# A change to a kernel

A Trainium2 kernel in raw Bass. Each change is traced through the code before it is run; then its result is given, and at the end why.

## The inputs

From the reference program:

~~~python
kernel_name = 'mk_gnn_resnorm_d1_gnn_r32_455fe7'
~~~

The reference program's inputs, by name, type and shape:

~~~text
x: float32 [3125, 128]
src: int32 [53125]
dst: int32 [53125]
L0_gnn_W1: float32 [128, 256]
L0_gnn_as1: float32 [4, 64]
L0_gnn_ad1: float32 [4, 64]
L0_gnn_b1: float32 [256]
L0_gnn_s1W: float32 [128, 256]
L0_gnn_s1b: float32 [256]
L0_gnn_W2: float32 [256, 256]
L0_gnn_as2: float32 [4, 64]
L0_gnn_ad2: float32 [4, 64]
L0_gnn_b2: float32 [256]
L0_gnn_s2W: float32 [256, 256]
L0_gnn_s2b: float32 [256]
L0_gnn_W3: float32 [256, 768]
L0_gnn_as3: float32 [6, 128]
L0_gnn_ad3: float32 [6, 128]
L0_gnn_b3: float32 [128]
L0_gnn_s3W: float32 [256, 128]
L0_gnn_s3b: float32 [128]
~~~

## The kernel

This version passes the check below. Parts that the changes do not touch are left out, as marked.

~~~python
from contextlib import ExitStack
import numpy as np
import concourse.bass as bass
from concourse import mybir
F32 = mybir.dt.float32
I32 = mybir.dt.int32
ALU = mybir.AluOpType
ACT = mybir.ActivationFunctionType
AX = mybir.AxisListType
P = 128
N = 3125
NB = -(-N // P)
NP = NB * P
E = 53125
TILES = 416
TG = 104
NG4 = TILES // TG
W = 32
GT = P // W
BN = W - 1
CUTS = 544
CG = 68
# ... lines 23 to 29 left out
        self.number, self.D, self.H, self.C, self.CT, self.tiles = number, D, H, C, CT, tiles
        self.ND = D // P
        self.HC = H * C
        self.OUT = self.HC if number < 2 else C
        self.ROW = D + H
# ... lines 35 to 45 left out
def three_layers(tiles):
    layers = []
    for number, (D, H, C, CT) in enumerate(((128, 4, 64, 16), (256, 4, 64, 16), (256, 6, 128, 8))):
        layers.append(Layer(number, D, H, C, CT, tiles, list(layers)))
    return layers
LAYERS = three_layers(TILES)
LAYERS_CUT = three_layers(CUTS)
def wide(ap, axis, shape):
    return ap.unsqueeze(axis).broadcast_to(shape)
def build(nc, x, src, dst, params, out):
    ctx = ExitStack()
    with ctx:
        sems = {}
        def sem(name):
            if name not in sems:
                sems[name] = ctx.enter_context(nc.semaphore(name))
            return sems[name]
        def sb(name, shape, dt=F32):
            return ctx.enter_context(nc.sbuf_tensor(name, shape, dt))
        table = [nc.dram_tensor(f"table{l.number}", (NP, l.ROW), F32, kind="Internal").ap() for l in LAYERS]
        dtable = [nc.dram_tensor(f"dtable{l.number}", (NP, l.H), F32, kind="Internal").ap() for l in LAYERS]
        xT_d = [nc.dram_tensor(f"xT{l.number}_d", (l.D, NP), F32, kind="Internal").ap() for l in LAYERS]
# ... lines 68 to 70 left out
        acc = sb("acc", [P, 12 * NP])
        dm = sb("dm", [6, NP])
        ring = sb("ring", [P, 4224])
        edges = sb("edges", [P, 3 * CUTS])
        idx = edges[:, 0:CUTS].bitcast(I32)
        dloc = edges[:, CUTS:2 * CUTS]
        factE = edges[:, 2 * CUTS:3 * CUTS]
        islot = sb("islot", [P, 2, 16], I32)
# ... lines 79 to 94 stand in the diff
        one_t = carve([P, 2, P])
        sums_operands = carve([P, 2048])
# ... lines 97 to 118 left out
        used[0] = 0
        t1 = carve([P, 768])
        xT = carve([P, 2, 256])
        xo = carve([P, 2, 262])
# ... lines 123 to 128 stand in the diff
        red = carve([P, P])
        stats = carve([P, 6])
        moment = carve([P, 2])
        moments = carve([P, NB, 2])
        scal = carve([P, NB])
        bias = carve([P, 512])
        ps = [ctx.enter_context(nc.psum_tensor(f"ps{i}", [P, 512], F32)) for i in range(8)]
        def g_rows(l):
            t = acc[:, 8 * NP:8 * NP + 2 * l.CT * l.ROW] if l.number == 1 else ring[:, 0:2 * l.CT * l.ROW]
            return t.rearrange("p (s c) -> p s c", c=l.ROW)
        def weighted_of(l, g):
            return sums_operands[:, g % 2 * GT * l.H * W:(g % 2 + 1) * GT * l.H * W]
        def onehots_of(l, par):
            at = 2 * GT * l.H * W + par * l.CT * W
            return sums_operands[:, at:at + l.CT * W]
        def sums(l):
            return acc[:, 0:l.Q * NP].rearrange("p (q n) -> p q n", n=NP)
        wts = ring[:, 0:1792]
        def ab(l, par):
            if l.number == 2 and par == 1:
                return edges[:, 0:1536]
            at = 1792 + par * l.Q * P
            return ring[:, at:at + l.Q * P]
        def prep(k, width=512, dt=F32):
            a = ring[0:TG, k * 512:k * 512 + NG4 * (width // 4)]
            if dt is I32:
                a = a.bitcast(I32)
            return a.rearrange("p (g e) -> p g e", g=NG4)
        srcR, dstR = prep(0, dt=I32), prep(1, dt=I32)
# ... lines 158 to 165 left out
        wofs, aofs, o = [], [], tail
# ... lines 167 to 172 left out
        prod = acc[:, o:o + 768]
        assert o + 768 <= 12 * NP
        def vvec(l):
            o = (0, 12, 36)[l.number]
            return vw[:, o:o + l.ND * 2 * l.H].rearrange("p (d h) -> p d h", h=2 * l.H)
        used[0] = 8 * NP
        def cut_carve(shape, dt=F32):
            size = int(np.prod(shape[1:]))
            a = acc[0:shape[0], used[0]:used[0] + size]
            used[0] += size
            assert used[0] <= 12 * NP, used[0]
            if dt is I32:
                a = a.bitcast(I32)
# ... lines 186 to 199 left out
        boundI = cut_carve([P, 1], I32)
        listI = cut_carve([P, TILES], I32)
        numI = cut_carve([CG, NG8], I32)
        num = cut_carve([CG, NG8])
        fromT = cut_carve([CG, NG8])
        fromI = cut_carve([CG, NG8], I32)
# ... lines 206 to 208 left out
        squares = cut_carve([P, P])
        block = ctx.enter_context(nc.Block())
# ... lines 211 to 217 stand in the diff
            for name in names:
                eng.sem_inc(sem(name), CREDIT[name])
        def give_dma(eng, at, *names):
            for k, name in enumerate(names):
                eng.dma_start(spare[0:1, at + 8 * k:at + 8 * k + 8],
                              src[0:8].unsqueeze(0)).then_inc(sem(name), CREDIT[name])
        def hold(eng, name):
            eng.sem_inc(sem("held_" + name), 1)
        def chunks(eng, l, chunk):
# ... lines 227 to 229 left out
            with eng.Fori(1, half - 1) as i:
# ... lines 231 to 238 left out
        def pipeline(eng, *stages):
            lags = [lag for lag, _ in stages]
            first, end = -(-max(lags) // 2), (NB + min(lags)) // 2
            def peeled(i):
                for lag, stage in stages:
                    if 0 <= i - lag < NB:
                        stage(i - lag, (i - lag) // 2, (i - lag) % 2)
            for i in range(min(lags), 2 * first):
                peeled(i)
            with eng.Fori(first, end) as j:
                for u in range(2):
                    for lag, stage in stages:
                        par = (u - lag) % 2
                        pair = j + (u - lag - par) // 2
                        stage(2 * j + (u - lag), pair, par)
            for i in range(2 * end, NB + max(lags)):
                peeled(i)
# ... lines 256 to 260 left out
        def due(engine, CT, t):
            return [k for k, at in enumerate(STEP_SLOTS[CT][engine]) if at == t]
        def bases(eng, l, c, lag=0):
            _, values = nc.values_load_multi_w_load_instructions(
                baseI[0:1, bass.ds(c * l.CT + DVE_LAG - lag, l.CT)], engines=[eng.engine], min_val=0, max_val=N,
                skip_runtime_bounds_check_because="destinations are node numbers")
            return values
# ... lines 268 to 273 stand in the diff
        def either(eng, layers, cut):
            eng.wait_ge(sem("cut_known"), 1)
            _, (cut_needed,) = nc.values_load_multi_w_load_instructions(
                spare[0:1, 32:33], engines=[eng.engine], min_val=0, max_val=1,
                skip_runtime_bounds_check_because="the flag is 0 or 1")
            with eng.If(cut_needed > 0):
                cut(eng)
                layers(LAYERS_CUT)
            with eng.Else():
                layers(LAYERS)
# ... lines 284 to 292 left out
        def cut_pool(pool):
            pool.wait_ge(sem("vectors"), 10)
# ... lines 295 to 298 left out
            hold(pool, "pool")
            for g in range(NG8):
                pool.indirect_dma_start(out=cutR[:, g, :], out_offset=None, in_=rows_d,
                                        in_offset=bass.IndirectOffsetOnAxis(ap=fromI[:, g:g + 1], axis=0)
# ... lines 303 to 306 left out
        def cut_pe(pe):
# ... lines 308 to 312 left out
            for k, (name, rows) in enumerate((("cut_edges", cutD), ("cut_edges", cutS), ("cut_factor", cutF))):
                pe.wait_ge(sem(name), 1)
                for g in range(NG8):
                    at = ps[2 + k][:, g * CG:(g + 1) * CG] if g < NG8 - 1 else ps[5 + k][:, 0:CG]
                    nc.tensor.transpose(at, rows[:, g, :], ident[0:CG, 0:CG]).then_inc(sem("cut_turned"), 1)
# ... lines 318 to 321 left out
        def cut_v(v):
# ... lines 323 to 355 left out
            v.tensor_tensor(cutS, cutS, cutX, ALU.add).then_inc(sem("cut_edges"), 1)
# ... lines 357 to 360 left out
            link(v.tensor_scalar(cutM[:, :, 1:P], cutL[:, :, 0:P - 1], -BIG, None, ALU.mult))
            link(v.tensor_tensor(cutM[:, :, P + 1:2 * P + 1], cutD, cutD[:, :, 0:1].broadcast_to([CG, NG8, P]), ALU.not_equal))
            v.tensor_scalar(cutM[:, :, P + 1:2 * P + 1], cutM[:, :, P + 1:2 * P + 1], -BIG, None, ALU.mult).then_inc(sem("cut_masks"), 1)
            link(v.tensor_tensor(cutX, cutF, cutN, ALU.mult))
# ... lines 365 to 381 left out
            link(v.tensor_tensor(cut4[:, 3, :], cut4[:, 1, :], cut4[:, 2, :], ALU.add))
            v.tensor_scalar(cut4[:, 2:4, :], cut4[:, 2:4, :], -BIG, None, ALU.mult).then_inc(sem("cut_joins"), 1)
            v.wait_ge(sem("cut_joins"), 1)
            v.sem_inc(sem("cut_ready"), 1)
# ... lines 386 to 391 stand in the diff
                left = E - whole
                sp.dma_start(rows[:, 0:3, :], arr[0:whole].rearrange("(g p e) -> p g e", g=3, p=TG)).then_inc(sem("edges_in"), 16)
# ... lines 394 to 398 left out
            sp.dma_start(nextI[0:TG - 2, 3:4], dst[P * (3 * TG + 1):P * (TILES - 1)].rearrange("(p e) -> p e", e=P)[:, 0:1], allow_slow_non_contiguous=True).then_inc(sem("nexts_in"), 16)
            sp.dma_start(nextI[TG - 2:TG - 1, 3:4], dst[P * (TILES - 1):P * (TILES - 1) + 1].unsqueeze(0), allow_slow_non_contiguous=True).then_inc(sem("nexts_in"), 16)
# ... lines 401 to 410 stand in the diff
            for k, rows in enumerate((srcF, dstF, factR)):
                sp.dma_start(rows_d[:, k * P:(k + 1) * P].rearrange("(g p) e -> p g e", p=TG), rows).then_inc(sem("edges_out"), 16)
# ... lines 413 to 416 left out
            def load_tile_scores(l, c, pair, par):
# ... lines 418 to 421 left out
                hold(sp, "sp")
                sp.wait_ge(sem("expo_ready"), after("expo_ready", n1 - 2))
                hold(sp, "sp")
                for t in range(l.CT):
                    j = t % GT
                    sp.dma_start(bblk[j * W:(j + 1) * W, par, t * l.H:(t + 1) * l.H],
                                 dtable[l.number][bass.ds(first[t], W), :]).then_inc(sem(f"bwin{par}"), 16)
                for h in range(l.H):
                    sp.dma_start(mask[h * l.CT:(h + 1) * l.CT, par, :],
                                 masks_d[bass.ds(c * l.CT, l.CT), :]).then_inc(sem(f"mask{par}"), 16)
                sp.dma_start(joins[0:1, par, 0:l.CT], joins_d[0:1, bass.ds(c * l.CT, l.CT)]).then_inc(sem(f"mask{par}"), 16)
                sp.dma_start(arow[0:1, par, 0:l.H * (l.CT + 1)].rearrange("p (h t) -> p h t", h=l.H)[:, :, 1:l.CT + 1],
                             wide(joins_d[1:2, bass.ds(c * l.CT, l.CT)], 1, [1, l.H, l.CT])).then_inc(sem(f"mask{par}"), 16)
            def load_block(l, k, pair, par):
                sp.wait_ge(sem("skip_done"), after("skip_done", NB * l.number + k + 1 - 2))
                hold(sp, "sp")
                sp.dma_start(xT[:, par, 0:l.D].rearrange("p (d n) -> p d n", n=P),
                             xT_d[l.number].rearrange("(d p) n -> p d n", p=P)[:, :, bass.ds(k * P, P)]).then_inc(sem(f"block_in{par}"), 16)
                if l.number == 2:
                    sp.wait_ge(sem("features"), after("features", NB * 2 + k + 1 - 2))
                    hold(sp, "sp")
# ... lines 443 to 455 stand in the diff
                sp.wait_ge(sem("row_turned"), after("row_turned", k + 1 - 2))
                if last:
                    sp.wait_ge(sem("last_rows_zero"), 1)
                hold(sp, "sp")
                sp.dma_start(xo[0:rows, par, 0:P], x[bass.ds(k * P, rows), :]).then_inc(sem(f"input{par}"), 16)
# ... lines 461 to 474 stand in the diff
                        if more:
                            load_tile_scores(l, *following(c, pair, par))
# ... lines 477 to 479 left out
                    sp.dma_start(wts[:, 0:l.ND * l.HC].rearrange("p (d c) -> p d c", c=l.HC),
                                 p["W"].rearrange("(d p) c -> p d c", p=P)).then_inc(sem("wts_in"), 16)
                    sp.dma_start(wts[:, l.ND * l.HC:l.ND * (l.HC + l.OUT)].rearrange("p (d c) -> p d c", c=l.OUT),
                                 p["sW"].rearrange("(d p) c -> p d c", p=P)).then_inc(sem("wts_in"), 16)
                    for k, name in enumerate(("b", "sb")):
# ... lines 485 to 487 left out
                    if s < 2:
                        pipeline(sp, (-1, load), (2, lambda k, pair, par: store_rows(s + 1, k, pair, par)))
                    else:
                        pipeline(sp, (-1, load))
                        for half, (b0, b1) in enumerate(((0, NB // 2), (NB // 2, NB - 1))):
# ... lines 493 to 496 left out
                        sp.dma_start(out[(NB - 1) * P:N, :], sums(l)[0:N - (NB - 1) * P, 0, (NB - 1) * P:NB * P]).then_inc(sem("out"), 16)
            either(sp, layers, cut_sp)
            sp.wait_ge(sem("out"), 48)
        @block.gpsimd
        def _(pool):
            give_dma(pool, 16, "rows0", "rows1")
# ... lines 503 to 505 left out
                               pattern=[[-1, P]], channel_multiplier=1).then_inc(sem("ident"), 1)
# ... lines 507 to 512 stand in the diff
            pool.wait_ge(sem("edges_out"), 48)
            pool.wait_ge(sem("joins_made"), 1)
            pool.wait_ge(sem("masks_out"), 32)
            def layers(plan):
                for l in plan:
# ... lines 518 to 526 stand in the diff
                        T = l.tile0 + c * l.CT
                        pool.wait_ge(sem(f"rows{par}"), after(f"rows{par}", l.slot0 + 16 * l.CT * pair))
                        hold(pool, "pool")
                        pool.tensor_copy(islot[:, par, 0:l.CT], idx[:, bass.ds(c * l.CT, l.CT)]).then_inc(sem("islot"), 1)
                        pool.wait_ge(sem("islot"), n + 1)
                        for t in range(l.CT):
                            pool.wait_ge(sem("summed"), after("summed", T - 2 * l.CT + t + 1))
                            hold(pool, "pool")
                            pool.indirect_dma_start(
                                out=rows[:, par * l.CT + t, :], out_offset=None, in_=table[s],
                                in_offset=bass.IndirectOffsetOnAxis(ap=islot[:, par, t:t + 1], axis=0)
                            ).then_inc(sem(f"rows{par}"), 16)
                    chunks(pool, l, gather)
            either(pool, layers, cut_pool)
        @block.scalar
        def _(act):
            give(act, "turned_copied", "window", "row_copied", "elu")
            def rows_turned(s, k, pair, par):
                l = LAYERS[s]
# ... lines 546 to 555 stand in the diff
                    HT = l.HT
                    act.wait_ge(sem("bases_made"), 1)
                    def score_step(step, c, pair, par):
                        n = l.chunk0 + c
                        halves = l.GROUPS // 2
                        if step < halves:
# ... lines 562 to 564 left out
                            nc.scalar.activation(one_t, ps[4][:, 0:2 * P].rearrange("p (g e) -> p g e", e=P),
                                                 ACT.Copy).then_inc(sem("turned_copied"), 1)
# ... lines 567 to 575 left out
                    def window(T, t, at, par, n_chunk):
# ... lines 577 to 580 left out
                        act.wait_ge(sem("window"), after("window", 4 * T))
                        nc.scalar.activation(firstcol[0:l.H, t % 2:t % 2 + 1], z[0:l.H, 416:417], ACT.Copy).then_inc(sem("window"), 1)
                        hold(act, "act")
                        nc.scalar.activation(sums(l)[:, :, bass.ds(at + 1, W - 1)],
                                             z[:, 0:l.QW].rearrange("p (q w) -> p q w", w=W)[:, :, 1:W],
                                             ACT.Copy).then_inc(sem("window"), 1)
                        nc.scalar.activation(dm[0:l.H, bass.ds(at + 1, W - 1)], z[0:l.H, 417:417 + W - 1],
                                             ACT.Copy).then_inc(sem("window"), 1)
                        act.wait_ge(sem("window"), after("window", 4 * T + 1))
                        hold(act, "act")
                        nc.scalar.activation(dm[0:l.H, bass.ds(at, 1)], dm[0:l.H, bass.ds(at, 1)], ACT.Identity,
                                             bias=firstcol[0:l.H, t % 2:t % 2 + 1], scale=facT[0:l.H, par, t:t + 1]).then_inc(sem("window"), 1)
# ... lines 593 to 607 left out
                    hold(act, "act")
                    def copy_block(k, pair, par):
                        act.wait_ge(sem("heads_done"), after("heads_done", NB * s + k + 1 - 2))
                        hold(act, "act")
                        nc.scalar.activation(ab(l, par)[:, 0:l.Q * P].rearrange("p (q n) -> p q n", n=P),
                                             sums(l)[:, :, bass.ds(k * P, P)], ACT.Copy).then_inc(sem("sums_copied"), 1)
                    def exponentials(k, pair, par):
                        act.wait_ge(sem("preact"), after("preact", NB * s + k + 1))
                        act.wait_ge(sem("features"), after("features", NB * s + k + 1 - 2))
                        hold(act, "act")
                        nc.scalar.activation(texp[:, par, 0:l.OUT], tsum[:, par, 0:l.OUT], ACT.Exp).then_inc(sem("elu"), 1)
                    if s < 2:
                        pipeline(act, (-1, copy_block), (2, lambda k, pair, par: rows_turned(s + 1, k, pair, par)), (0, exponentials))
                    else:
                        pipeline(act, (-1, copy_block), (0, exponentials))
                        act.wait_ge(sem("variances"), 1)
                        nc.scalar.activation(scal, scal, ACT.Sqrt).then_inc(sem("deviations"), 1)
            either(act, layers, cut_act)
        @block.tensor
        def _(pe):
            give(pe, "turned", "turned_used", "summed", "heads_done", "skip_done", "row_scored", "row_turned")
# ... lines 629 to 632 left out
                    nc.tensor.transpose(ps[k][:, g * TG:(g + 1) * TG], rows[:, g, :], ident[0:TG, 0:TG]).then_inc(sem("edges_turned"), 1)
            pe.wait_ge(sem("ones"), 1)
# ... lines 635 to 641 stand in the diff
                    pe.wait_ge(sem(f"input{par}"), 16 * (pair + 1))
                else:
                    pe.wait_ge(sem("features"), after("features", NB * (s - 1) + k + 1))
                pe.wait_ge(sem("row_copied"), after("row_copied", NB * s + k + 1 - 2))
                hold(pe, "pe")
                for d in range(l.ND):
                    last = nc.tensor.transpose(ps[4 + par][:, d * P:(d + 1) * P], xo[:, par, d * P:(d + 1) * P], ident[:, :])
                last.then_inc(sem("row_turned"), 1)
            def score_rows(s, k, pair, par):
# ... lines 651 to 657 stand in the diff
                last.then_inc(sem("row_scored"), 1)
            pipeline(pe, (0, lambda k, pair, par: turn_rows(0, k, pair, par)), (1, lambda k, pair, par: score_rows(0, k, pair, par)))
            def layers(plan):
                for l in plan:
                    s, H, CT, HT = l.number, l.H, l.CT, l.HT
                    rows = g_rows(l)
                    def turn(c, par, g):
                        pe.wait_ge(sem("turned_copied"), after("turned_copied", pairs_before(l, c, g)))
# ... lines 666 to 669 left out
                    def expand(c, pair, par, g):
                        gg = l.group0 + c * l.GROUPS + g
                        if g % 2 == 0:
                            pe.wait_ge(sem("turned_copied"), after("turned_copied", pairs_before(l, c, g) + 1))
# ... lines 674 to 679 left out
                    def score_step(step, c, pair, par):
# ... lines 681 to 701 left out
                        else:
                            pe.wait_ge(sem("wT"), n + 1)
                            hold(pe, "pe")
# ... lines 705 to 707 left out
                    def chunk(c, pair, par, more):
                        for t in range(CT):
                            T = l.tile0 + c * CT + t
# ... lines 711 to 715 left out
                            pe.wait_ge(sem("window"), after("window", 4 * (T - 3)))
                            pe.wait_ge(sem("merged"), after("merged", T - 3))
                            w = weighted_of(l, g)[:, t % GT * H * W:(t % GT + 1) * H * W]
                            for d in range(l.ND):
                                nc.tensor.matmul(z[:, d * H * W:(d + 1) * H * W], lhsT=rows[:, par * CT + t, d * P:(d + 1) * P],
                                                 rhs=w, start=True, stop=True)
                            nc.tensor.matmul(z[0:H, 416:416 + W], lhsT=wE[:, par, t * H:(t + 1) * H],
                                             rhs=onehots_of(l, par)[:, t * W:(t + 1) * W], start=True, stop=True).then_inc(sem("summed"), 1)
# ... lines 724 to 726 left out
                    chunks(pe, l, chunk)
                    agg_done(pe, l)
# ... lines 729 to 734 stand in the diff
                    last.then_inc(sem("dm_turned"), 1)
                    pe.wait_ge(sem("rden"), 2 * (s + 1))
                    halves = ((0, 0, 3), (2, 3, 6)) if s == 2 else ((0, 0, 4),)
                    def head_products(k, pair, par):
                        eb = NB * s + k
                        pe.wait_ge(sem("sums_copied"), eb + 1)
                        pe.wait_ge(sem("scaled"), after("scaled", eb + 1 - 2))
                        for bank, h0, h1 in halves:
                            for h in range(h0, h1):
                                at = (h - h0) * l.C
                                for d in range(l.ND):
                                    last = nc.tensor.matmul(ps[bank + par][:, at:at + l.C],
                                                            lhsT=ab(l, par)[:, (d * H + h) * P:(d * H + h + 1) * P],
                                                            rhs=Wv[:, d, h * l.C:(h + 1) * l.C], start=d == 0, stop=d == l.ND - 1)
                        last.then_inc(sem("heads_done"), 1)
                    def skip_product(k, pair, par):
                        ins = 2 if s == 2 else 1
                        pe.wait_ge(sem(f"block_in{par}"), 16 * PAIRS[par] * s + 16 * ins * (pair + 1))
                        bank = ps[4 + par] if s == 2 else ps[2 + par]
                        for d in range(l.ND):
                            last = nc.tensor.matmul(bank[:, 0:l.OUT], lhsT=xT[:, par, d * P:(d + 1) * P], rhs=sWv[:, d, :],
                                                    start=d == 0, stop=d == l.ND - 1)
                        last.then_inc(sem("skip_done"), 1)
                    if s < 2:
                        pipeline(pe, (0, head_products), (2, lambda k, pair, par: turn_rows(s + 1, k, pair, par)),
                                 (0, skip_product), (2, lambda k, pair, par: score_rows(s + 1, k, pair, par)))
                    else:
                        pipeline(pe, (0, head_products), (0, skip_product))
            either(pe, layers, cut_pe)
        @block.vector
        def _(v):
            step = [0]
            def link(ins):
                step[0] += 1
                ins.then_inc(sem("prep_step"), 1)
# ... lines 770 to 775 stand in the diff
            link(v.memset(nextI, -1))
            v.sem_inc(sem("nexts_clear"), 1)
# ... lines 778 to 788 left out
            link(v.tensor_tensor(factR, factR, lastR, ALU.mult))
            v.tensor_scalar(factR, factR, 1.0, None, ALU.add).then_inc(sem("factors_made"), 1)
# ... lines 791 to 793 left out
            link(v.tensor_scalar(mt[:, :, P + 1:2 * P + 1], mt[:, :, P + 1:2 * P + 1], -BIG, None, ALU.mult))
            v.wait_ge(sem("last_made"), 1)
            v.tensor_scalar(mt[:, :, 1:P], lastR[:, :, 0:P - 1], -BIG, None, ALU.mult).then_inc(sem("masks_made"), 1)
# ... lines 797 to 802 left out
            v.wait_ge(sem("dstE"), 1)
            link(v.memset(baseI[:, 0:DVE_LAG], 0))
# ... lines 805 to 810 stand in the diff
            v.tensor_scalar(spare[0:1, 32:33], rows4[:, 3, 0:1], float(W), None, ALU.is_ge).then_inc(sem("cut_known"), 1)
            v.wait_ge(sem("cut_known"), 1)
            link(v.memset(rows4[:, 2, 0:1], 1.0))
            link(v.tensor_tensor(rows4[:, 2, 1:TILES], dstE[0:1, 1:TILES], rows4[:, 0, 0:TILES - 1], ALU.not_equal))
# ... lines 815 to 840 stand in the diff
                for l in plan:
                    s, H, CT, HT, C1 = l.number, l.H, l.CT, l.HT, l.CT + 1
                    rows = g_rows(l)
                    half = l.GROUPS // 2
                    steps = half + 5
# ... lines 846 to 852 stand in the diff
                    v.wait_ge(sem("bases_made"), 1)
                    def onehots(c, par, g):
                        v.tensor_tensor(onehots_of(l, par)[:, g * P:(g + 2) * P].rearrange("p (t w) -> p t w", w=W),
                                        wide(iota[:, :], 1, [P, 2 * GT, W]),
                                        wide(dloc[:, bass.ds(c * CT + g * GT, 2 * GT)], 2, [P, 2 * GT, W]),
                                        ALU.is_equal).then_inc(sem("onehots"), 1)
                    def score_step(step, c, pair, par):
# ... lines 860 to 864 left out
                        elif step == half:
                            v.wait_ge(sem("turned_used"), after("turned_used", l.group0 + (c + 1) * l.GROUPS))
                            v.wait_ge(sem(f"rows{par}"), after(f"rows{par}", l.slot0 + 16 * CT * (pair + 1)))
                            v.tensor_tensor(by_head(sc[:, 0:HT]), rows[:, par * CT:(par + 1) * CT, l.D:l.ROW].rearrange("p t h -> p h t"),
                                            ps[5][:, 0:HT].rearrange("p (t h) -> p h t", h=H), ALU.add).then_inc(sem("score_sum"), 1)
                            v.wait_ge(sem("score_sum"), n + 1)
                            v.scalar_tensor_tensor(out=scl[:, 0:HT], in0=sc[:, 0:HT], scalar=SLOPE, in1=sc[:, 0:HT],
                                                   op0=ALU.mult, op1=ALU.max).then_inc(sem("scored"), 1)
                        elif step == half + 1:
                            v.wait_ge(sem("score_turned"), n + 1)
                            v.wait_ge(sem(f"mask{par}"), l.mask0 + 16 * l.MASKS * (pair + 1))
                            v.tensor_tensor_scan(fsc[0:HT, :], mask[0:HT, par, 0:P], ps[6][0:HT, 0:P], 0.0,
                                                 ALU.add, ALU.max).then_inc(sem("forward"), 1)
                            v.wait_ge(sem("forward"), n + 1)
                            v.tensor_tensor_scan(mseg[0:HT, ::-1], mask[0:HT, par, P:0:-1], fsc[0:HT, ::-1], 0.0,
                                                 ALU.add, ALU.max).then_inc(sem("segmax"), 1)
                        elif step == half + 2:
# ... lines 882 to 885 left out
                            v.tensor_tensor_scan(urow[:, 0:H * C1], arow[:, par, 0:H * C1], qrow[:, 0:H * C1], 0.0,
                                                 ALU.add, ALU.max).then_inc(sem("chain"), 1)
                            v.wait_ge(sem("chain"), n + 1)
                            v.tensor_tensor(by_head(vrow[:, 0:HT]), with_carry(urow)[:, :, 0:CT], wide(joins[:, par, 0:CT], 1, [1, H, CT]),
                                            ALU.add).then_inc(sem("incoming"), 1)
# ... lines 891 to 894 left out
                        elif step == half + 3:
                            v.wait_ge(sem("spread"), 2 * (n + 1))
                            v.scalar_tensor_tensor(out=mrun[0:HT, :], in0=mask[0:HT, par, P + 1:2 * P + 1], scalar=ps[7][0:HT, 256:257],
                                                   in1=mseg[0:HT, :], op0=ALU.add, op1=ALU.max).then_inc(sem("run_max"), 1)
# ... lines 899 to 902 left out
                            v.tensor_tensor(by_head(fdg[0:H, 0:HT]), by_head(fac[0:H, par, 0:HT]),
                                            wide(ident[0:H, 0:H], 2, [H, H, CT]), ALU.mult).then_inc(sem("own_factor"), 1)
                            v.wait_ge(sem("own_factor"), n + 1)
                            v.tensor_reduce(facT[0:H, par, 0:CT], fdg[0:H, 0:HT].rearrange("p (h t) -> p t h", h=H),
                                            axis=AX.X, op=ALU.add).then_inc(sem("head_factor"), 1)
                        else:
                            v.wait_ge(sem("weights_turned"), n + 1)
                            v.tensor_tensor(wE[:, par, 0:HT].rearrange("p (t h) -> p t h", h=H),
                                            ps[6][:, 128:128 + HT].rearrange("p (h t) -> p t h", h=H),
                                            wide(factE[:, bass.ds(c * CT, CT)], 2, [P, CT, H]), ALU.mult).then_inc(sem("weights"), 1)
# ... lines 913 to 927 left out
                    def merge(T, t, par, at):
                        z = ps[t % 4]
                        v.wait_ge(sem("window"), after("window", 4 * T + 4))
                        v.wait_ge(sem("merged"), after("merged", T))
                        v.tensor_tensor(tmp[:, t % 2, 0:l.Q].rearrange("p (d h) -> p d h", h=H),
                                        sums(l)[:, :, bass.ds(at, 1)].rearrange("p (d h) o -> p d (h o)", h=H),
                                        wide(fac[:, par, 0:HT].rearrange("p (h t) -> p t h", h=H)[:, t, :], 1, [P, l.ND, H]),
                                        ALU.mult).then_inc(sem("kept"), 1)
                        v.wait_ge(sem("kept"), T + 1)
                        v.tensor_tensor(sums(l)[:, :, bass.ds(at, 1)].rearrange("p q o -> p (q o)"), tmp[:, t % 2, 0:l.Q],
                                        z[:, 0:l.QW].rearrange("p (q w) -> p q w", w=W)[:, :, 0], ALU.add).then_inc(sem("merged"), 1)
# ... lines 939 to 959 left out
                    v.memset(sums(l)[:, :, N:NP], 0.0).then_inc(sem("pads"), 1)
                    v.memset(dm[:, N:NP], 0.0).then_inc(sem("pads"), 1)
                    v.wait_ge(sem("pads"), 2 * (s + 1))
                    v.wait_ge(sem("wts_in"), 64 * (s + 1))
                    v.tensor_tensor(bias[:, 0:l.OUT], bias[:, 0:l.OUT], bias[:, l.OUT:2 * l.OUT], ALU.add).then_inc(sem("bias_made"), 1)
# ... lines 965 to 967 left out
                    v.tensor_scalar(r, ps[7][:, 0:NB * H], 1e-16, None, ALU.add).then_inc(sem("rden"), 1)
# ... lines 969 to 983 left out
                    def combine(k, pair, par):
                        eb = NB * s + k
                        dep = combining(k)
                        v.wait_ge(sem("elu"), after("elu", eb + 1 - 2))
                        v.wait_ge(sem("heads_done"), after("heads_done", eb + 1))
                        hold(v, "dve")
                        t = tsum[:, par, 0:l.OUT]
                        if s < 2:
                            dep(v.tensor_tensor(t1[:, 0:l.HC].rearrange("p (h c) -> p h c", c=l.C),
                                                ps[par][:, 0:l.HC].rearrange("p (h c) -> p h c", c=l.C),
                                                wide(rden[:, bass.ds(k * H, H)], 2, [P, H, l.C]), ALU.mult))
                            v.wait_ge(sem("skip_done"), after("skip_done", eb + 1))
                            v.tensor_tensor(t, t1[:, 0:l.HC], ps[2 + par][:, 0:l.OUT], ALU.add).then_inc(sem("scaled"), 1)
                        else:
                            for half in range(2):
                                last = v.tensor_tensor(t1[:, half * 384:(half + 1) * 384].rearrange("p (h c) -> p h c", c=l.C),
                                                       ps[2 * half + par][:, 0:384].rearrange("p (h c) -> p h c", c=l.C),
                                                       wide(rden[:, bass.ds(k * H + 3 * half, 3)], 2, [P, 3, l.C]), ALU.mult)
                                dep(last)
                            dep(v.tensor_reduce(red[:, :], t1[:, 0:l.HC].rearrange("p (h c) -> p c h", c=l.C), axis=AX.X, op=ALU.add))
                            v.wait_ge(sem("skip_done"), after("skip_done", eb + 1))
                            v.scalar_tensor_tensor(out=t, in0=red[:, :], scalar=1.0 / H, in1=ps[4 + par][:, 0:l.OUT],
                                                   op0=ALU.mult, op1=ALU.add).then_inc(sem("scaled"), 1)
                        v.wait_ge(sem("scaled"), after("scaled", eb + 1))
                        v.tensor_tensor(t, t, bias[:, 0:l.OUT], ALU.add).then_inc(sem("preact"), 1)
                    def activate(k, pair, par):
                        eb = NB * s + k
                        dep = activating(k)
                        v.wait_ge(sem("elu"), after("elu", eb + 1))
# ... lines 1013 to 1019 stand in the diff
                            v.wait_ge(sem(f"block_in{par}"), 16 * PAIRS[par] * s + 32 * (pair + 1))
                            dep(v.tensor_tensor(e, t, e, ALU.max))
                            dep(v.tensor_tensor(red, e, x0[:, par, :], ALU.add))
                            v.tensor_copy(y, red).then_inc(sem("kept_sum"), 1)
                            dep(v.bn_stats(stats, red))
                            hold(v, "dve")
                            dep(v.bn_aggr(moment, stats))
                            hold(v, "dve")
                            v.tensor_copy(moments[:, bass.ds(k, 1), :].rearrange("p a b -> p (a b)"), moment).then_inc(sem("features"), 1)
                    if s < 2:
                        pipeline(v, (0, combine), (1, activate), (2, lambda k, pair, par: scores_out(s + 1, k, pair, par)))
                    else:
                        pipeline(v, (0, combine), (1, activate))
                        v.wait_ge(sem("features"), after("features", 3 * NB))
                        v.wait_ge(sem("kept_sum"), NB)
                        v.tensor_scalar(scal, moments[:, :, 1], EPS, None, ALU.add).then_inc(sem("variances"), 1)
# ... lines 1036 to 1038 left out
                        for k in range(NB):
                            y = sums(l)[:, 0, k * P:(k + 1) * P]
                            last = v.tensor_scalar(y, y, moments[:, k, 0:1], scal[:, k:k + 1], ALU.subtract, ALU.mult)
                            if k in (NB // 2 - 1, NB - 2, NB - 1):
                                last.then_inc(sem("normalized"), 1)
            either(v, layers, cut_v)
def kernel(**inputs):
# ... lines 1046 to 1049 left out
    def put(name):
        a = np.ascontiguousarray(inputs[name])
        arrays["in_" + name] = a
        return nc.dram_tensor("in_" + name, a.shape, mybir.dt.from_np(a.dtype), kind="ExternalInput").ap()
# ... lines 1054 to 1062 left out
~~~

## The check

Each version is built for the chip and then run in the instruction-level simulator with its race detector on. The run must end, and the outputs must be finite and agree with the reference within bounds. A version can fail by a data race, a semaphore race, a deadlock, NaN or inf, wrong values, a read of memory that it has not written, or a refusal by the build. The simulator fills memory that was never written with NaN and refuses most reads of bytes that still belong to an earlier tile.

## Change 1, to the kernel above

~~~diff
--- before.py
+++ after.py
@@ -79,16 +79,16 @@
         baseI = sb("baseI", [1, 2 + CUTS], I32)
         ident = sb("ident", [P, P])
         iota = sb("iota", [P, W])
-        spare = sb("spare", [1, 34], I32)
+        spare = sb("spare", [1, 50], I32)
         ones = sb("ones", [1, P])
         vw = sb("vw", [P, 5 * 12])
-        arena = sb("arena", [P, 4768])
+        arena = sb("arena", [P, 4744])
         used = [0]
         def carve(shape, dt=F32):
             size = int(np.prod(shape[1:]))
             a = arena[0:shape[0], used[0]:used[0] + size]
             used[0] += size
-            assert used[0] <= 4768, used[0]
+            assert used[0] <= 4744, used[0]
             if len(shape) == 3:
                 a = a.rearrange("p (a b) -> p a b", b=shape[2])
             return a
@@ -123,6 +123,7 @@
         bo = carve([P, 2, 6])
         xoT = carve([P, 2, 256])
         tsum = carve([P, 2, 256])
+        all_scores = tsum.rearrange("p a b -> p (a b)")[:, 0:NB * 8].rearrange("p (b c) -> p b c", c=8)
         texp = carve([P, 2, 256])
         rden = carve([P, NB * 6])
         x0 = carve([P, 2, P])
@@ -211,7 +212,7 @@
         CREDIT = {"turned": 8, "turned_used": 8, "turned_copied": 8, "expo_ready": 2, "summed": 32,
                   "window": 16, "merged": 8, "row_out0": 16, "row_out1": 16, "scores_out": 2, "heads_done": 2,
                   "skip_done": 2, "row_scored": 2, "row_turned": 2, "row_copied": 2, "scaled": 2, "preact": 2, "elu": 2,
-                  "features": 2, "rows0": 16, "rows1": 16}
+                  "features": 2, "rows0": 16, "rows1": 16, "xT_out0": 16, "xT_out1": 16, "scores_kept": 2}
         def after(name, count):
             return CREDIT.get(name, 0) + count
         def give(eng, *names):
@@ -268,6 +269,11 @@
         PAIRS = (NB - NB // 2, NB // 2)
         def pairs_before(l, c, g):
             return l.group0 // 2 + c * (l.GROUPS // 2) + g // 2
+        def table0_stored(eng):
+            eng.wait_ge(sem("features_out"), 32)
+            eng.wait_ge(sem("scores_stored"), 32)
+            for par in range(2):
+                eng.wait_ge(sem(f"xT_out{par}"), after(f"xT_out{par}", 16 * PAIRS[par]))
         def agg_done(eng, l):
             eng.wait_ge(sem("window"), after("window", 4 * (l.tile0 + l.tiles)))
             eng.wait_ge(sem("merged"), after("merged", l.tile0 + l.tiles))
@@ -386,6 +392,7 @@
         @block.sync
         def _(sp):
             give_dma(sp, 0, "row_out0", "row_out1")
+            give_dma(sp, 34, "xT_out0", "xT_out1")
             sp.wait_ge(sem("pad_set"), 2)
             for rows, arr in ((srcR, src), (dstR, dst)):
                 whole = 3 * TG * P
@@ -401,10 +408,10 @@
             for l, o, a in zip(LAYERS, wofs, aofs):
                 p = params[l.number]
                 sp.dma_start(acc[:, o:o + l.ND * l.HC].rearrange("p (d c) -> p d c", c=l.HC),
-                             p["W"].rearrange("(d p) c -> p d c", p=P)).then_inc(sem("weights_in"), 16)
+                             p["W"].rearrange("(d p) c -> p d c", p=P)).then_inc(sem("weights_in" if l.number else "weights_in0"), 16)
                 for k, name in enumerate(("as", "ad")):
                     row = p[name].rearrange("h c -> (h c)").unsqueeze(0).broadcast_to([P, l.HC])
-                    sp.dma_start(acc[:, a + k * l.HC:a + (k + 1) * l.HC], row).then_inc(sem("weights_in"), 16)
+                    sp.dma_start(acc[:, a + k * l.HC:a + (k + 1) * l.HC], row).then_inc(sem("weights_in" if l.number else "weights_in0"), 16)
             sp.wait_ge(sem("src_float"), 1)
             sp.wait_ge(sem("dst_float"), 1)
             sp.wait_ge(sem("factors_made"), 1)
@@ -443,13 +450,16 @@
                     sp.dma_start(x0[:, par, :], table[0][bass.ds(k * P, P), 0:P]).then_inc(sem(f"block_in{par}"), 16)
             def store_rows(s, k, pair, par):
                 l = LAYERS[s]
-                sp.wait_ge(sem("scores_out"), after("scores_out", 2 * (NB * s + k + 1)))
+                sp.wait_ge(sem("scores_out"), after("scores_out", 2 * (NB * (s - 1) + k + 1)))
                 hold(sp, "sp")
-                at = 0 if s else l.D
-                sp.dma_start(table[s][bass.ds(k * P, P), at:l.ROW], xo[:, par, at:l.ROW]).then_inc(sem(f"row_out{par}"), 16)
+                sp.dma_start(table[s][bass.ds(k * P, P), :], xo[:, par, 0:l.ROW]).then_inc(sem(f"row_out{par}"), 16)
                 sp.dma_start(dtable[s][bass.ds(k * P, P), :], bo[:, par, 0:l.H]).then_inc(sem(f"row_out{par}"), 16)
                 sp.dma_start(xT_d[s].rearrange("(d p) n -> p d n", p=P)[:, :, bass.ds(k * P, P)],
                              xoT[:, par, 0:l.D].rearrange("p (d n) -> p d n", n=P)).then_inc(sem(f"row_out{par}"), 16)
+            def store_transposed(k, pair, par):
+                sp.wait_ge(sem("row_copied"), after("row_copied", k + 1))
+                hold(sp, "sp")
+                sp.dma_start(xT_d[0][:, bass.ds(k * P, P)], xoT[:, par, 0:P]).then_inc(sem(f"xT_out{par}"), 16)
             def load_input(k, pair, par):
                 last = isinstance(k, int) and k == NB - 1
                 rows = N - (NB - 1) * P if last else P
@@ -461,14 +471,20 @@
             sp.dma_start(table[0][0:N, 0:P], x).then_inc(sem("features_out"), 16)
             sp.wait_ge(sem("pad_rows_zero"), 1)
             sp.dma_start(table[0][N:NP, 0:P], t1[0:NP - N, 0:P]).then_inc(sem("features_out"), 16)
-            pipeline(sp, (-2, load_input), (0, lambda k, pair, par: store_rows(0, k, pair, par)))
+            pipeline(sp, (-2, load_input), (0, store_transposed))
+            sp.wait_ge(sem("scores_kept"), after("scores_kept", NB))
+            H0 = LAYERS[0].H
+            sp.dma_start(table[0][:, P:P + H0].rearrange("(b p) h -> p b h", p=P), all_scores[:, :, 0:H0]).then_inc(sem("scores_stored"), 16)
+            sp.dma_start(dtable[0].rearrange("(b p) h -> p b h", p=P), all_scores[:, :, H0:2 * H0]).then_inc(sem("scores_stored"), 16)
             def layers(plan):
                 for l in plan:
                     s = l.number
                     sp.wait_ge(sem("masks_out"), 32)
                     sp.wait_ge(sem("layer_clear"), 2 * (s + 1))
+                    if s == 0:
+                        table0_stored(sp)
                     for par in range(2):
-                        sp.wait_ge(sem(f"row_out{par}"), after(f"row_out{par}", 48 * PAIRS[par] * (s + 1)))
+                        sp.wait_ge(sem(f"row_out{par}"), after(f"row_out{par}", 48 * PAIRS[par] * s))
                     sp.wait_ge(sem("bases_made"), 1)
                     load_tile_scores(l, 0, 0, 0)
                     def chunk(c, pair, par, more):
@@ -507,6 +523,7 @@
             pool.iota(iotaI, pattern=[[1, W]], base=0, channel_multiplier=0).then_inc(sem("iota"), 1)
             pool.memset(acc[:, 0:4 * NP], 0.0).then_inc(sem("sums_zero"), 1)
             pool.memset(dm[:, :], 0.0).then_inc(sem("sums_zero"), 1)
+            pool.memset(acc[:, 4 * NP:8 * NP], 0.0).then_inc(sem("sums_zero"), 1)
             pool.wait_ge(sem("row_turned"), after("row_turned", NB - 2))
             pool.memset(xo[:, 0, 0:P], 0.0).then_inc(sem("last_rows_zero"), 1)
             pool.wait_ge(sem("idx_made"), 1)
@@ -518,9 +535,9 @@
                     s = l.number
                     rows = g_rows(l)
                     for par in range(2):
-                        pool.wait_ge(sem(f"row_out{par}"), after(f"row_out{par}", 48 * PAIRS[par] * (s + 1)))
+                        pool.wait_ge(sem(f"row_out{par}"), after(f"row_out{par}", 48 * PAIRS[par] * s))
                     if s == 0:
-                        pool.wait_ge(sem("features_out"), 32)
+                        table0_stored(pool)
                     hold(pool, "pool")
                     def gather(c, pair, par, more):
                         n = l.chunk0 + c
@@ -546,10 +563,18 @@
                 tb = NB * s + k
                 act.wait_ge(sem("row_turned"), after("row_turned", tb + 1))
                 act.wait_ge(sem("row_scored"), after("row_scored", tb + 1 - 2))
-                act.wait_ge(sem(f"row_out{par}"), after(f"row_out{par}", 48 * (PAIRS[par] * s + pair)))
+                if s == 0:
+                    act.wait_ge(sem(f"xT_out{par}"), after(f"xT_out{par}", 16 * pair))
+                else:
+                    act.wait_ge(sem(f"row_out{par}"), after(f"row_out{par}", 48 * (PAIRS[par] * (s - 1) + pair)))
                 hold(act, "act")
                 nc.scalar.activation(xoT[:, par, 0:l.D], ps[4 + par][:, 0:l.D], ACT.Copy).then_inc(sem("row_copied"), 1)
-            pipeline(act, (0, lambda k, pair, par: rows_turned(0, k, pair, par)))
+            def keep_scores(k, pair, par):
+                act.wait_ge(sem("row_scored"), after("row_scored", k + 1))
+                hold(act, "act")
+                nc.scalar.activation(all_scores[:, bass.ds(k, 1), :].rearrange("p b c -> p (b c)"), ps[6 + par][:, 0:8],
+                                     ACT.Copy).then_inc(sem("scores_kept"), 1)
+            pipeline(act, (0, lambda k, pair, par: rows_turned(0, k, pair, par)), (1, keep_scores))
             def layers(plan):
                 for l in plan:
                     s = l.number
@@ -635,7 +660,7 @@
             pe.wait_ge(sem("dstE"), 1)
             nc.tensor.matmul(ps[3][:, 0:TILES], lhsT=ones[0:1, :], rhs=dstE[0:1, :], start=True, stop=True).then_inc(sem("firsts"), 1)
             nc.tensor.matmul(ps[6][0:1, 0:TILES], lhsT=ident[:, P - 1:P], rhs=dstE, start=True, stop=True).then_inc(sem("firsts"), 1)
-            pe.wait_ge(sem("vectors"), 10)
+            pe.wait_ge(sem("vectors"), 2)
             def turn_rows(s, k, pair, par):
                 l = LAYERS[s]
                 if s == 0:
@@ -651,7 +676,10 @@
                 l = LAYERS[s]
                 tb = NB * s + k
                 pe.wait_ge(sem("row_copied"), after("row_copied", tb + 1))
-                pe.wait_ge(sem("scores_out"), after("scores_out", 2 * (tb + 1 - 2)))
+                if s == 0:
+                    pe.wait_ge(sem("scores_kept"), after("scores_kept", k + 1 - 2))
+                else:
+                    pe.wait_ge(sem("scores_out"), after("scores_out", 2 * (tb - NB + 1 - 2)))
                 for d in range(l.ND):
                     last = nc.tensor.matmul(ps[6 + par][:, 0:2 * l.H], lhsT=xoT[:, par, d * P:(d + 1) * P], rhs=vvec(l)[:, d, :],
                                             start=d == 0, stop=d == l.ND - 1)
@@ -729,6 +757,7 @@
                     pe.wait_ge(sem("wts_in"), 64 * (s + 1))
                     Wv = wts[:, 0:l.ND * l.HC].rearrange("p (d c) -> p d c", c=l.HC)
                     sWv = wts[:, l.ND * l.HC:l.ND * (l.HC + l.OUT)].rearrange("p (d c) -> p d c", c=l.OUT)
+                    pe.wait_ge(sem("vectors"), 10)
                     pe.wait_ge(sem("pads"), 2 * (s + 1))
                     for k in range(NB):
                         last = nc.tensor.transpose(ps[7][:, k * H:(k + 1) * H], dm[0:H, k * P:(k + 1) * P], ident[0:H, 0:H])
@@ -770,6 +799,17 @@
                 v.wait_ge(sem("prep_step"), step[0])
             give(v, "expo_ready", "merged", "scores_out", "scaled", "preact", "features")
             v.memset(t1[0:NP - N, 0:P], 0.0).then_inc(sem("pad_rows_zero"), 1)
+            def score_vectors(layers):
+                for l in layers:
+                    o, a = wofs[l.number], aofs[l.number]
+                    for k in range(2):
+                        for d in range(l.ND):
+                            v.tensor_tensor(prod[:, 0:l.HC], acc[:, o + d * l.HC:o + (d + 1) * l.HC],
+                                            acc[:, a + k * l.HC:a + (k + 1) * l.HC], ALU.mult).then_inc(sem("vproduct"), 1)
+                            v.wait_ge(sem("vproduct"), (0, 2, 6)[l.number] + k * l.ND + d + 1)
+                            v.tensor_reduce(vvec(l)[:, d, k * l.H:(k + 1) * l.H], prod[:, 0:l.HC].rearrange("p (h c) -> p h c", c=l.C),
+                                            axis=AX.X, op=ALU.add).then_inc(sem("vectors"), 1)
+                            v.wait_ge(sem("vectors"), (0, 2, 6)[l.number] + k * l.ND + d + 1)
             v.memset(srcR[:, 3, :], 0).then_inc(sem("pad_set"), 1)
             v.memset(dstR[:, 3, :], N).then_inc(sem("pad_set"), 1)
             v.memset(ones[:, :], 1.0).then_inc(sem("ones"), 1)
@@ -805,6 +845,8 @@
             v.tensor_copy(baseI[:, DVE_LAG:DVE_LAG + TILES], dstE[0:1, :]).then_inc(sem("bases_made"), 1)
             v.wait_ge(sem("firsts"), 2)
             link(v.tensor_tensor(dloc[:, 0:TILES], dstE, ps[3][:, 0:TILES], ALU.subtract))
+            v.wait_ge(sem("weights_in0"), 48)
+            score_vectors(LAYERS[0:1])
             link(v.tensor_copy(rows4[:, 0, :], ps[6][0:1, 0:TILES]))
             link(v.tensor_tensor(rows4[:, 2, :], rows4[:, 0, :], dstE[0:1, :], ALU.subtract))
             link(v.tensor_reduce(rows4[:, 3, 0:1], rows4[:, 2, :], axis=AX.X, op=ALU.max))
@@ -815,26 +857,16 @@
             link(v.tensor_tensor(rows4[:, 1, :], dstE[0:1, :], rows4[:, 0, :], ALU.not_equal))
             link(v.tensor_tensor(rows4[:, 3, :], rows4[:, 1, :], rows4[:, 2, :], ALU.add))
             v.tensor_scalar(rows4[:, 2:4, :], rows4[:, 2:4, :], -BIG, None, ALU.mult).then_inc(sem("joins_made"), 1)
-            v.wait_ge(sem("weights_in"), 144)
-            for l, o, a in zip(LAYERS, wofs, aofs):
-                for k in range(2):
-                    for d in range(l.ND):
-                        v.tensor_tensor(prod[:, 0:l.HC], acc[:, o + d * l.HC:o + (d + 1) * l.HC],
-                                        acc[:, a + k * l.HC:a + (k + 1) * l.HC], ALU.mult).then_inc(sem("vproduct"), 1)
-                        v.wait_ge(sem("vproduct"), (0, 2, 6)[l.number] + k * l.ND + d + 1)
-                        v.tensor_reduce(vvec(l)[:, d, k * l.H:(k + 1) * l.H], prod[:, 0:l.HC].rearrange("p (h c) -> p h c", c=l.C),
-                                        axis=AX.X, op=ALU.add).then_inc(sem("vectors"), 1)
-                        v.wait_ge(sem("vectors"), (0, 2, 6)[l.number] + k * l.ND + d + 1)
-            v.memset(acc[:, 4 * NP:8 * NP], 0.0).then_inc(sem("sums_zero"), 1)
             def scores_out(s, k, pair, par):
                 l = LAYERS[s]
                 tb = NB * s + k
                 v.wait_ge(sem("row_scored"), after("row_scored", tb + 1))
-                v.wait_ge(sem(f"row_out{par}"), after(f"row_out{par}", 48 * (PAIRS[par] * s + pair)))
+                v.wait_ge(sem(f"row_out{par}"), after(f"row_out{par}", 48 * (PAIRS[par] * (s - 1) + pair)))
                 v.tensor_copy(xo[:, par, l.D:l.ROW], ps[6 + par][:, 0:l.H]).then_inc(sem("scores_out"), 1)
                 v.tensor_copy(bo[:, par, 0:l.H], ps[6 + par][:, l.H:2 * l.H]).then_inc(sem("scores_out"), 1)
-            pipeline(v, (0, lambda k, pair, par: scores_out(0, k, pair, par)))
-            v.wait_ge(sem("row_out0"), after("row_out0", 48 * PAIRS[0]))
+            v.wait_ge(sem("weights_in"), 96)
+            score_vectors(LAYERS[1:])
+            table0_stored(v)
             v.memset(vrow[:, :], 0.0)
             v.memset(urow[:, :], 0.0).then_inc(sem("carry_clear"), 1)
             def layers(plan):
@@ -846,7 +878,7 @@
                     by_head = lambda a: a.rearrange("p (h t) -> p h t", h=H)
                     with_carry = lambda a: a[:, 0:H * C1].rearrange("p (h t) -> p h t", h=H)
                     for par in range(2):
-                        v.wait_ge(sem(f"row_out{par}"), after(f"row_out{par}", 48 * PAIRS[par] * (s + 1)))
+                        v.wait_ge(sem(f"row_out{par}"), after(f"row_out{par}", 48 * PAIRS[par] * s))
                     v.memset(arow, -BIG).then_inc(sem("layer_clear"), 1)
                     v.memset(bblk[:, :, :], 0.0).then_inc(sem("layer_clear"), 1)
                     v.wait_ge(sem("layer_clear"), 2 * (s + 1))
@@ -1013,7 +1045,7 @@
                         e, t = texp[:, par, 0:l.OUT], tsum[:, par, 0:l.OUT]
                         dep(v.tensor_scalar(e, e, 1.0, -1.0, ALU.min, ALU.add))
                         if s < 2:
-                            v.wait_ge(sem(f"row_out{par}"), after(f"row_out{par}", 48 * (PAIRS[par] * (s + 1) + pair)))
+                            v.wait_ge(sem(f"row_out{par}"), after(f"row_out{par}", 48 * (PAIRS[par] * s + pair)))
                             v.tensor_tensor(xo[:, par, 0:l.OUT], t, e, ALU.max).then_inc(sem("features"), 1)
                         else:
                             y = sums(l)[:, 0, bass.ds(k * P, P)]
~~~

### Trace

1. Inventory, in diff order.
- `spare` 34→50 words, `arena` 4768→4744.
- `all_scores` becomes a 200-column view of `tsum`.
- `CREDIT` gains `xT_out0`, `xT_out1` and `scores_kept`.
- New `table0_stored`.
- sp: `give_dma(sp, 34, ...)`; weight loads split over `weights_in0`/`weights_in`; `store_rows` loses layer 0; new `store_transposed`; two bulk score stores; layer waits rebased to `s`.
- pool: the memset of `acc[:, 4*NP:8*NP]` moves here; waits rebased.
- act: `rows_turned` branches on s; new `keep_scores` reads `ps[6 + par]`.
- PE: `vectors` wait 10→2, with 10 required later; `score_rows` waits on `scores_kept` for s == 0.
- v: `score_vectors` is split in two, `scores_out(0)` is gone, and waits are rebased.

2. Sizes. N = 3125, NB = 25, NP = 3200. `all_scores` needs 25*8 = 200 of the 512 columns of `tsum`. The second arena overlay sums to 768+512+524+12+512+512+512+150+256+128+6+2+50+25+512 = 4481 words, below 4744. The first overlay is in left-out lines. `spare` and `arena` together shrink by 8 words. `give_dma` at 34 covers 34:42 and 42:50, exactly inside 50, and clear of the flag at 32:33.

3. The weight split. Layer 0 posts W, as and ad: 3*16 = 48 on `weights_in0`, which v awaits as 48. Layers 1 and 2 post 6*16 = 96 on `weights_in`, awaited as 96. `score_vectors` on layer 0 raises `vectors` to 2 (k = 0, 1 with ND = 1). Layers 1 and 2 add 4 each, giving 10. These agree with the PE waits of 2 and 10.

4. Rebased row counts. For s = 1, stores add 48 per block, and `scores_out` uses `NB * (s - 1)`. At block 0 of layer 1, `store_rows` awaits 2 + 2*1 = 4, while the credit of 2 plus two copies give 4. The writer's wait in `activate` becomes 16 + 48*pair for s = 0, so pair 0 is covered by the credit. The layer waits of 16 + 48*PAIRS*s are 16 at s = 0. Consistent.

5. The `xT_out` credits. `rows_turned(0)` on block 0 awaits `xT_out0` ≥ 16 + 0, met by the `give_dma` credit of 16. At block 24 pair = 12, so 16 + 192 = 208, reached after blocks 0 to 22 of even parity (12 stores). The final count is 16 + 16*13 = 224, which `table0_stored` asks for parity 0. Closed by `give_dma(sp, 34, "xT_out0", "xT_out1")`.

6. The `scores_kept` credits: who supplies the 2? `after(name, count)` adds `CREDIT["scores_kept"]` = 2 to every wait. The givers printed are:
- act: `give(act, "turned_copied", "window", "row_copied", "elu")`
- PE: `"turned", "turned_used", "summed", "heads_done", "skip_done", "row_scored", "row_turned"`
- v: `"expo_ready", "merged", "scores_out", "scaled", "preact", "features"`
- sp: `row_out0/1` and `xT_out0/1`
- pool: `rows0/1`

Every other entry of `CREDIT` appears there; `scores_kept` appears in none. The name is new, so unchanged left-out lines cannot carry it, and the diff adds no `give` for it. Its only increment is the activation in `keep_scores`.

7. First trips by hand. On PE the lags are 0 and 1, so `first` = 1 and i = 0, 1 are peeled. At i = 0, `turn_rows(0)` runs. At i = 1, `turn_rows(1)` runs, then `score_rows(0)`. That stage awaits `row_copied` ≥ 2 + 1 = 3, which act reaches after its copy of block 0. It then awaits `scores_kept` ≥ 2 + (0 + 1 - 2) = 1, and the value is 0.

On act, i = 0 runs `rows_turned(0)`. At i = 1, `rows_turned(1)` awaits `row_turned` ≥ 4 and `row_scored` ≥ 2 + 2 - 2 = 2, both met (the latter by PE's credit). Then `keep_scores(0)` awaits `row_scored` ≥ 2 + 0 + 1 = 3. PE supplied only 2, and the third comes from `score_rows(0)`.

PE therefore waits on act's first copy, and act waits on PE's first product. Neither can move. Even without that cycle, sp would await `after("scores_kept", 25)` = 27 against 25 increments.

8. Who else might release the pair? sp's `store_transposed` only raises `xT_out`, and v never touches `scores_kept`. v stalls at `table0_stored`, because sp never reaches the bulk stores. The stall holds under every schedule.

9. PSUM bank 6. `score_vectors(LAYERS[0:1])` now precedes `link(v.tensor_copy(rows4[:, 0, :], ps[6][0:1, 0:TILES]))`. PE, released by `vectors` ≥ 2, may write `ps[6][:, 0:8]` in `score_rows(0)` with no wait on that VectorE copy. The Trainium skill's page on PSUM says that a TensorE write and another engine's access to one bank and quadrant at the same time is a collision, so this place would be unordered. However, that matmul stands behind the `scores_kept` wait of step 7 and never issues.

10. The overlay. `all_scores` occupies arena columns 2328:2528, beneath first-overlay buffers. v clears `vrow`, `urow`, `arow` and `bblk` only after `table0_stored`, which includes `scores_stored` ≥ 32. That closes the reuse for those clears.

11. The pool memset of `acc[:, 4*NP:8*NP]` is now earlier. Whether anything staged lies in that range depends on `tail`, in left-out lines. `cut_pool` awaiting `vectors` ≥ 10 before filling `cut_carve` space from 8*NP is compatible with the weights lying above it, but does not prove it. No finding rests here.

12. Weighing. The uncredited `scores_kept` stops PE and act at the first block on every schedule. The bank 6 overlap is a real gap, but its write is never reached. The forecast is a hang, with PE held at `score_rows(0)` and act at `keep_scores(0)`.

Verdict before the run: it deadlocks (chance of passing: 3 in 100).

### Result

The version deadlocked.

~~~text
DeadlockException: Deadlock detected!
simulate(): machine quiescent with 10 timeline(s) still parked — deadlock:
  Core 0: PE waits for ACT, ACT waits for PE.
  The program has branches, so an instruction said to be still to come may never run.
  Core 0: PE is stuck at I-22231 (Matmult, kernel.py:684): scores_kept (Sem125) is 0 and must be >= 1. ACT I-8055 (Activation, kernel.py:575) would add 1, but comes 1 instruction after I-8054, where ACT is stuck; 4 more instructions would add to it.
  Core 0: ACT is stuck at I-8054 (EventSemaphore, just before kernel.py:575): row_scored (Sem168) is 2 and must be >= 3. PE I-22231 (Matmult, kernel.py:684) would add 1, but PE is stuck at it; 24 more instructions would add to it.
  Core 0: SP is stuck at I-105 (EventSemaphore, just before kernel.py:470): row_turned (Sem119) is 4 and must be >= 5. PE I-22248 (Matmult, kernel.py:673) would add 1, but comes 6 instructions after I-22231, where PE is stuck; 22 more instructions would add to it.
  Core 0: PL is stuck at I-4921 (Memset, kernel.py:528): row_turned (Sem119) is 4 and must be >= 25. PE I-22248 (Matmult, kernel.py:673) would add 1, but comes 6 instructions after I-22231, where PE is stuck; 22 more instructions would add to it.
  Core 0: DVE is stuck at I-28445 (EventSemaphore, just before kernel.py:870): scores_stored (Sem126) is 0 and must be >= 32. SP I-158 (DMACopy, kernel.py:477) would add 16, but comes 23 instructions after I-105, where SP is stuck; 1 more instruction would ad
~~~

## Trying a fix

Steps 6 and 7 found it: PE at I-22231 needs `scores_kept` at 1 against 0, and ACT at I-8054 needs `row_scored` at 3 against 2. ACT must supply the credit of 2. Step 9's unordered read of bank 6 needs the VectorE copy before `score_vectors`.

~~~diff
--- before.py
+++ after.py
@@ -558,5 +558,5 @@
         @block.scalar
         def _(act):
-            give(act, "turned_copied", "window", "row_copied", "elu")
+            give(act, "turned_copied", "window", "row_copied", "elu", "scores_kept")
             def rows_turned(s, k, pair, par):
                 l = LAYERS[s]
@@ -846,7 +846,7 @@
             v.wait_ge(sem("firsts"), 2)
             link(v.tensor_tensor(dloc[:, 0:TILES], dstE, ps[3][:, 0:TILES], ALU.subtract))
+            link(v.tensor_copy(rows4[:, 0, :], ps[6][0:1, 0:TILES]))
             v.wait_ge(sem("weights_in0"), 48)
             score_vectors(LAYERS[0:1])
-            link(v.tensor_copy(rows4[:, 0, :], ps[6][0:1, 0:TILES]))
             link(v.tensor_tensor(rows4[:, 2, :], rows4[:, 0, :], dstE[0:1, :], ALU.subtract))
             link(v.tensor_reduce(rows4[:, 3, 0:1], rows4[:, 2, :], axis=AX.X, op=ALU.max))
~~~

The credit makes `scores_kept` 2 at the start and 27 after 25 blocks, matching PE's waits and SP's total. `link` completes the read of `ps[6]` before `vectors` reaches 2, so PE's first product follows it. The remaining risk lies in left-out buffer placements: the earlier pool memset over `acc[:, 4 * NP:8 * NP]` and `all_scores` over the first arena overlay. Both are likely sound, so a pass is expected. Chance of passing: 84 in 100.

The patched version passed the check.

The run confirms that the credit clears the deadlock (no chip run was made). The moved copy was not tested alone. "Step 9's unordered read" is not proven: SP's left-out lines may already order the input loads behind that copy, so this hunk guessed and may add more order than needed. "ACT must supply" is too strict: the credit needs a giver, not that engine. Layer 0's `score_vectors` now stands behind the copy.

## Why change 1 failed

The deciding rule comes from the code: `after` adds the entry in `CREDIT` to every count passed through it, so some engine has to post that amount. With none of it posted, PE's first wait, for 1, finds 0. Before the change, the same PE stage waited on `scores_out`, which `give(v, ...)` credits. A chip would hang too, since both waits are real and every increment still to come stands behind them on PE or ACT; no chip run shows it.

The trace in hindsight. Steps 6 and 7 decided it, and both hold. Step 8's stall of VectorE at `table0_stored` is confirmed as well.

Step 9's bank 6 concern, called "a real gap" in step 12, is not proved. PE has no direct wait on the `rows4` copy, but SP's left-out lines may order the input loads behind it. The patched version moves the copy ahead of `score_vectors`, so its pass does not show whether the order was missing before.

Step 11 rested on left-out lines and drew no finding. Step 10's overlay of the first-layout buffers also depends on left-out carves. The patched version keeps both placements, and its run reported no fault in them.

To carry over. When a change adds a semaphore to a credit table whose value is added to every wait, check that some engine posts that credit, and work out the first wait with the initial value.
